# A change to a kernel

A Trainium2 kernel in raw Bass. Each change is traced through the code before it is run; then its result is given, and at the end why.

## The inputs

From the reference program:

~~~python
kernel_name = 'mk_adj_resnorm_d2_adj_r2_8f942a'
_drawn_inputs = setup_inputs
def setup_inputs(seed: int=0):
    np.random.seed(seed)
    _w = jnp.asarray
    def _rec_inputs():
        import jax
        import jax.numpy as jnp
        _gk = jax.random.key(seed)
        x = -0.000929 + 1 * jax.random.normal(jax.random.fold_in(_gk, 1), (8192, 128), jnp.float32)
        _a = jax.random.bernoulli(jax.random.fold_in(_gk, 2), 0.000244141, (8192, 8192))
        _a = jnp.logical_or(_a, jnp.swapaxes(_a, -1, -2))
        _a = jnp.logical_or(_a, jnp.eye(8192, dtype=bool))
        _af = _a.astype(jnp.float32)
        adj = _af
        return (x, adj)
    x, adj = _rec_inputs()
    def _L0_gnn_setup():
        import jax, jax.numpy as jnp
        import numpy as np
        N = 4096
        F_IN = 128
        H = 2
        DH = 64
        NEG = -1000000000.0
        key = jax.random.key(seed)
        k1, k2, k3, k4, k5 = jax.random.split(key, 5)
        node_features = jax.random.normal(k1, (N, F_IN), dtype=jnp.float32)
        adj = (jax.random.uniform(k2, (N, N)) < 32.0 / N).astype(jnp.float32)
        adj = jnp.maximum(adj, jnp.eye(N, dtype=jnp.float32))
        W = jax.random.normal(k3, (H, F_IN, DH), dtype=jnp.float32) * 0.1
        a_self = jax.random.normal(k4, (H, DH), dtype=jnp.float32) * 0.1
        a_neigh = jax.random.normal(k5, (H, DH), dtype=jnp.float32) * 0.1
        bias = jnp.zeros((H * DH,), dtype=jnp.float32)
        return {'node_features': node_features, 'adj_matrix': adj, 'W': W, 'a_self': a_self, 'a_neigh': a_neigh, 'bias': bias}
    _L0_gnn_all = _L0_gnn_setup()
    _L0_gnn_in = {k: v for k, v in _L0_gnn_all.items() if k in ('W', 'a_self', 'a_neigh', 'bias')}
    del _L0_gnn_all
    def _L1_gnn_setup():
        import jax, jax.numpy as jnp
        import numpy as np
        N, D = (4096, 128)
        EDGE_PROB = 0.005
        COS_EPS = 1e-08
        key = jax.random.key(seed)
        kx, ka = jax.random.split(key)
        x = jax.random.normal(kx, (N, D), dtype=jnp.float32)
        adj = (jax.random.uniform(ka, (N, N)) < EDGE_PROB).astype(jnp.float32)
        return {'t': jnp.float32(0.0), 'x': x, 'adj': adj, 'alpha': jnp.float32(0.5), 'beta': jnp.float32(1.0)}
    _L1_gnn_all = _L1_gnn_setup()
    _L1_gnn_in = {k: v for k, v in _L1_gnn_all.items() if k in ('t', 'alpha', 'beta')}
    del _L1_gnn_all
    return {'x': x, 'adj': adj, 'L0_gnn_W': _L0_gnn_in['W'], 'L0_gnn_a_self': _L0_gnn_in['a_self'], 'L0_gnn_a_neigh': _L0_gnn_in['a_neigh'], 'L0_gnn_bias': _L0_gnn_in['bias'], 'L1_gnn_t': _L1_gnn_in['t'], 'L1_gnn_alpha': _L1_gnn_in['alpha'], 'L1_gnn_beta': _L1_gnn_in['beta']}
def setup_inputs(seed=0):
    import zlib
    import numpy as np
    out = dict(_drawn_inputs(seed))
    spreads = {'L0_gnn_bias': (0.0, 0.1)}
    factors = {}
    for name, (base, spread) in spreads.items():
        noise = np.random.default_rng([zlib.crc32(name.encode()), seed]).standard_normal(out[name].shape)
        drawn = base * np.exp(spread * noise) if base else spread * noise
        out[name] = jnp.asarray(drawn.astype(out[name].dtype))
    for name, factor in factors.items():
        out[name] = (out[name] * factor).astype(out[name].dtype)
    return out
~~~

## The kernel

This version passes the check below. Parts that the changes do not touch are left out, as marked.

~~~python
from contextlib import ExitStack
import concourse.bass as bass
from concourse import mybir
from concourse.alu_op_type import AluOpType as ALU
ACT = mybir.ActivationFunctionType
F32 = mybir.dt.float32
F16 = mybir.dt.float16
I32 = mybir.dt.int32
U32 = mybir.dt.uint32
BF16 = mybir.dt.bfloat16
AX_X = mybir.AxisListType.X
RMAX = bass.bass_isa.ReduceOp.max
P = 128
LN_EPS = 1e-5
NORM_FLOOR = 1e-8
SPLIT = 4096.0
def graph_layers_kernel(nc, x, adj, W, a_self, a_neigh, bias, t_in, alpha, beta, out):
    N, D = x.shape
    H, _, DH = W.shape
    NT = N // P
    GB = 4
    GW = GB * P
    NG = N // GW
    CJ = 4
    RING = 4
    CYC = CJ * RING
    TURNS = NT // CYC
    WC = D + H
    VC = 3 * WC + 1
    XC = 2 * D + 2
    DC = 2 * D
    AC = DC + D + 1
    AHEAD = 3
    SB = 4
    NE = 4
    NH = 4
    QT = 4
    NQ = NT // QT
    BITS = 16
    WPT = P // BITS
    NW = NT * WPT
    LEVELS = 3
    SLOTS = 16
    SELF = SLOTS
    ROW = D + 2
    STEPS = (8, 10, 12, SLOTS)
    NGB = 2 * QT
    DQ = 4
    NDQ = 4
    LINKS0 = 52
    LINKS1 = 12
    LINKS_A, LINKS_B = 17, 8
    assert NW <= 512 and NGB * (NT // NGB) == NT
    assert D == P and H * DH == D and NG * GW == N and TURNS * CYC == NT and NG % 2 == 0
    adj_chunks = adj.rearrange("(c t p) (g w) -> g c p t w", t=CJ, p=P, w=GW)
    scratch = nc.dram_tensor("scratch_rows", (N, ROW), F32, kind="Internal").ap()
# ... lines 57 to 59 left out
    with ExitStack() as ctx:
        def sb(name, shape, dt):
            return ctx.enter_context(nc.sbuf_tensor(name, shape, dt))
        def sem(name):
            return ctx.enter_context(nc.semaphore(name))
        psum = ctx.enter_context(nc.psum_tensor("psum", [P, 8, 512], F32))
# ... lines 66 to 69 left out
        TABLE = NT * (VC + 1) // 2
        arena = sb("arena", [P, TABLE + N], F32)
        V = arena[:, 0:TABLE].bitcast(BF16).rearrange("p (t c) -> p t c", c=VC + 1)
# ... lines 73 to 75 left out
        LISTS = NGB * SLOTS * ROW
        rows = arena[:, 0:LISTS].rearrange("p (b s c) -> p b s c", b=NGB, s=SLOTS)
        at = [LISTS]
        def carve(n, dt=F32):
            at[0] += n
            assert LISTS >= TABLE and at[0] <= TABLE + N
            piece = arena[:, at[0] - n:at[0]]
            return piece if dt == F32 else piece.bitcast(dt)
# ... lines 84 to 93 left out
        G = wide[:].rearrange("p (t c) -> p t c", c=WC)
        xsplit = wide[:].bitcast(F16)[:, 0:NT * XC].rearrange("p (t c) -> p t c", c=XC)
        PROD = SLOTS * D
        prod = [wide[:, i * PROD:(i + 1) * PROD].rearrange("p (s d) -> p s d", d=D) for i in range(2)]
        DIAG = DQ * P
# ... lines 99 to 101 left out
        SL = QT * (SLOTS + 1)
# ... lines 103 to 130 left out
        counts = sb("counts", [P, NT + 1], F32)
        most = sb("most", [P, NT + 1], F32)
        steps = sb("steps", [P, NT + 1], I32)
        due = sb("due", [P, NT], F32)
        due_i = sb("due_i", [P, NT], I32)
        degree = sb("degree", [P, NT], F32)
        node_q = sb("node_q", [P, GB], F32)
        sm = sb("sm", [P, 40], F32)
        shorts = sm[:, 38:39]
        smax, negmax = sm[:, 0:H], sm[:, 2:2 + H]
        alpha_t, beta_t = sm[:, 4:5], sm[:, 5:6]
        neg_beta, neg_abs, c0 = sm[:, 6:7], sm[:, 7:8], sm[:, 8:9]
        beta_scale, sig, neg_sig, n_c0, sig_s = sm[:, 9:10], sm[:, 10:11], sm[:, 11:12], sm[:, 12:13], sm[:, 13:14]
        mean, ss, var, rstd, nn = (sm[:, 16 + 4 * i:20 + 4 * i] for i in range(5))
        gmax = sm[:, 36:36 + H]
        dx_f = (ta, tb)
        unit_f = (tc[:], u[:, :, 0:D])
        rden = sb("rden", [P, GB, H], F32)
        mhalf = sb("mhalf", [P, GB], F32)
        x_in = [sem(f"x_in{k}") for k in range(4)]
        w_in = sem("w_in")
        a_in = sem("a_in")
        bias_in = sem("bias_in")
        ab_in = sem("ab_in")
        chunk_in = [sem(f"chunk_in{s}") for s in range(RING)]
        chunk_free = sem("chunk_free")
        consts = sem("consts")
        ids_ready = sem("ids_ready")
        wx_ready = sem("wx_ready")
        xT_ps = sem("xT_ps")
        xT_sb = sem("xT_sb")
        h_ps = sem("h_ps")
        h_sb = sem("h_sb")
        smax_ready = sem("smax_ready")
        gmax_ready = sem("gmax_ready")
        negmax_ready = sem("negmax_ready")
        e_ready = sem("e_ready")
        eh_ready = sem("eh_ready")
        part_hi = sem("part_hi")
        rest1 = sem("rest1")
        part_mid = sem("part_mid")
        table_ready = sem("table_ready")
        scal_ready = sem("scal_ready")
        scal_exp = sem("scal_exp")
        sums_ready = sem("sums_ready")
        sums_free = sem("sums_free")
        elu_in = sem("elu_in")
        elu_exp = sem("elu_exp")
        var_ready = sem("var_ready")
        rstd_ready = sem("rstd_ready")
        norm_in = sem("norm_in")
        norm_pow = sem("norm_pow")
        x1_ready = sem("x1_ready")
        words_ready = sem("words_ready")
        words_free = sem("words_free")
        words_sb = sem("words_sb")
        words_used = sem("words_used")
        rows_ready = sem("rows_ready")
        rows_stored = sem("rows_stored")
        x1_hi = sem("x1_hi")
        x1_lo = sem("x1_lo")
        all_norms = sem("all_norms")
        unit_f32 = sem("unit_f32")
        unit_ps = sem("unit_ps")
        unit_hi_ready = sem("unit_hi_ready")
        unit_ready = sem("unit_ready")
        dx_f32 = sem("dx_f32")
        dx_hi_ready = sem("dx_hi_ready")
        dx_ready = sem("dx_ready")
        total_ps = sem("total_ps")
        total_read = sem("total_read")
        score_ps = sem("score_ps")
        score_exp = sem("score_exp")
        edge_ready = sem("edge_ready")
        hi_ready = sem("hi_ready")
        lo_ready = sem("lo_ready")
        split_free = sem("split_free")
        acc_ready = sem("acc_ready")
        diff_summed = sem("diff_summed")
        u_free = sem("u_free")
        att_copied = sem("att_copied")
        out_ready = sem("out_ready")
        stored = sem("stored")
        row_free = sem("row_free")
        dis_ready = sem("dis_ready")
        dve_chain = sem("dve_chain")
        dve_chain1 = sem("dve_chain1")
        wait_carrier = sem("wait_carrier")
        counted = sem("counted")
        counts_max = sem("counts_max")
        chosen = sem("chosen")
        gather_start = sem("gather_start")
        gathered = [sem(f"gathered{i}") for i in range(NGB)]
        index_ready = sem("index_ready")
        index_used = sem("index_used")
        cos_ready = sem("cos_ready")
        cos_exp = sem("cos_exp")
        coef_ready = sem("coef_ready")
        diag_ready = sem("diag_ready")
        diag_used = sem("diag_used")
        tile_done = sem("tile_done")
        total32_ps = sem("total32_ps")
        total32_read = sem("total32_read")
        near_read = sem("near_read")
        g_var = sem("g_var")
        g_rstd = sem("g_rstd")
        g_out = sem("g_out")
        g_stored = sem("g_stored")
        g_out_free = sem("g_out_free")
        acc = psum[:, 0:GB, :]
        block = ctx.enter_context(nc.Block())
        @block.sync
        def _(sp):
            sp.dma_start(Wx[:, 0:D].rearrange("p (h d) -> p h d", h=H),
                         W.rearrange("h f d -> f h d")).then_inc(w_in, 16)
            sp.dma_start(a_bc[:], a_neigh.rearrange("h d -> (h d)").partition_broadcast(P)).then_inc(a_in, 16)
            sp.dma_start(alpha_t, alpha.rearrange("a b -> (a b)").partition_broadcast(P)).then_inc(ab_in, 16)
            sp.dma_start(beta_t, beta.rearrange("a b -> (a b)").partition_broadcast(P)).then_inc(ab_in, 16)
            for k in range(4):
                sp.dma_start(nodes[:, k * (NT // 4):(k + 1) * (NT // 4), 0:D], x_quarters[k]).then_inc(x_in[k], 16)
            sp.wait_ge(wx_ready, 1)
            sp.dma_start(bias_bc[:], bias.partition_broadcast(P)).then_inc(bias_in, 16)
            def load_chunks(layer):
                with sp.Fori(0, NG) as g:
                    with sp.Fori(0, TURNS) as turn:
                        for s in range(RING):
                            sp.wait_ge(chunk_free, layer * NG * TURNS * RING + (g * TURNS + turn) * RING + s + 1)
                            sp.dma_start(ring[:, s], adj_chunks[g, turn * RING + s]).then_inc(chunk_in[s], 16)
            load_chunks(0)
            sp.wait_ge(chosen, 1)
            dense = sp.value_load(steps[0:1, NT:NT + 1], min_val=0, max_val=1)
            with sp.If(dense > 0):
                load_chunks(1)
            with sp.Else():
                with sp.Fori(0, NQ) as q:
                    sp.wait_ge(g_out, q + 1)
                    sp.dma_start(out_groups[q], tb[:]).then_inc(g_stored, 16)
                    sp.wait_ge(g_stored, q * 16 + 16)
                    sp.sem_inc(g_out_free, 1)
            sp.nop()
        @block.gpsimd
        def _(pool):
            pool.memset(mhalf[:], -0.5).then_inc(consts, 1)
            pool.memset(ones16[:], 1.0).then_inc(consts, 1)
            pool.memset(zeros[:], 0.0).then_inc(consts, 1)
            pool.memset(ident[:], 0.0).then_inc(consts, 1)
            pool.wait_ge(consts, 4)
            pool.affine_select(out=ident[:], in_=ident[:], compare_op=ALU.not_equal, fill=1.0, base=0,
                               pattern=[[-1, P]], channel_multiplier=1).then_inc(consts, 1)
            pool.memset(bits[:], 0.0).then_inc(consts, 1)
            for r in range(BITS):
                pool.wait_ge(consts, 6 + r)
                pool.affine_select(out=bits[:], in_=bits[:], compare_op=ALU.not_equal, fill=float(2 ** r), base=-r,
                                   pattern=[[-BITS, WPT]], channel_multiplier=1).then_inc(consts, 1)
            pool.iota(due_i[:], pattern=[[P, NT]], base=1, channel_multiplier=1).then_inc(ids_ready, 1)
            pool.wait_ge(smax_ready, 1)
            pool.partition_all_reduce(gmax, smax, P, RMAX).then_inc(gmax_ready, 1)
            with pool.Fori(0, NG) as g:
                tiles = bass.ds(g * GB, GB)
                pool.wait_ge(var_ready, g + 1)
                pool.tensor_tensor(rstd, var, mhalf[:, 0:GB], ALU.pow).then_inc(rstd_ready, 1)
                pool.tensor_tensor(dis[:, tiles], deg[:, tiles], mhalf[:, 0:GB], ALU.pow).then_inc(dis_ready, 1)
                pool.wait_ge(norm_in, g + 1)
                pool.tensor_tensor(rnorm[:, tiles], norm2[:, tiles], mhalf[:, 0:GB], ALU.pow).then_inc(norm_pow, 1)
            pool.wait_ge(counted, 1)
            pool.partition_all_reduce(most[:], counts[:], P, RMAX).then_inc(counts_max, 1)
            pool.wait_ge(chosen, 1)
            dense = pool.value_load(steps[0:1, NT:NT + 1], min_val=0, max_val=1)
            with pool.If(dense > 0):
                with pool.Fori(0, NQ // 2) as q2:
                    for b in range(2):
                        tiles = bass.ds((q2 * 2 + b) * QT, QT)
                        pool.wait_ge(unit_ps, q2 * 2 + 1)
                        pool.tensor_tensor(unit_f[b], nodes[:, tiles, 0:D],
                                           rnorm[:, tiles].unsqueeze(2).broadcast_to([P, QT, D]),
                                           ALU.mult).then_inc(unit_f32, 1)
                with pool.Fori(0, NG) as g:
                    pool.wait_ge(var_ready, g + NG + 1)
                    pool.tensor_tensor(rstd, var, mhalf[:, 0:GB], ALU.pow).then_inc(rstd_ready, 1)
                    pool.wait_ge(out_ready, g + 1)
                    pool.dma_start(out_groups[g], tb[:]).then_inc(stored, 16)
                    pool.wait_ge(stored, g * 16 + 16)
                    pool.sem_inc(row_free, 1)
                pool.wait_ge(stored, 16 * NG)
            with pool.Else():
                def gather(q, half):
                    pool.wait_ge(index_ready, q + 1)
                    for b in range(QT):
                        def take(s):
                            c = b * SLOTS + s
                            pool.indirect_dma_start(
                                rows[:, half * QT + b, s, :], None, scratch,
                                bass.IndirectOffsetOnAxis(ap=index_q[:, half, c:c + 1], axis=0),
                                bounds_check=N - 1, oob_is_err=False).then_inc(gathered[half * QT + b], 16)
                        taken = pool.value_load(steps[0:1, bass.ds(q * QT + b, 1)], min_val=STEPS[0], max_val=SLOTS)
                        for s in range(STEPS[0]):
                            take(s)
                        for lo, hi in zip(STEPS, STEPS[1:]):
                            with pool.If(taken > lo):
                                for s in range(lo, hi):
                                    take(s)
                        pool.nop()
                def near_pow(q):
                    pool.wait_ge(g_var, q + 1)
                    pool.tensor_tensor(rstd, var, mhalf[:, 0:GB], ALU.pow).then_inc(g_rstd, 1)
                pool.wait_ge(rows_stored, 16 * NG)
                pool.wait_ge(gather_start, 1)
                gather(0, 0)
                gather(1, 1)
                with pool.Fori(0, NQ // 2 - 1) as q2:
                    for half in range(2):
                        pool.wait_ge(diag_used, (q2 * 2 + half + 1) * QT * SLOTS // DQ + NDQ)
                        gather(q2 * 2 + half + 2, half)
                        near_pow(q2 * 2 + half)
                near_pow(NQ - 2)
                near_pow(NQ - 1)
            pool.nop()
        @block.scalar
        def _(act):
            with act.Fori(0, NQ // 2) as q2:
                act.wait_ge(h_ps, q2 * 2 + 1)
                for b in range(2):
                    act.wait_ge(xT_ps, q2 * 2 + b + 1)
                    act.activation(xT[:, b, :], psum[:, b, :], ACT.Copy).then_inc(xT_sb, 1)
            act.wait_ge(scal_ready, 1)
            act.activation(c0, neg_abs, ACT.Exp).then_inc(scal_exp, 1)
            act.activation(sig, alpha_t, ACT.Exp, scale=-1.0).then_inc(scal_exp, 1)
            act.wait_ge(negmax_ready, 1)
            for h in range(H):
                act.activation(G[:, :, D + h], G[:, :, D + h], ACT.Exp, bias=negmax[:, h:h + 1]).then_inc(e_ready, 1)
            for k in range(TURNS):
                tiles = slice(k * CYC, (k + 1) * CYC)
                act.wait_ge(eh_ready, k + 1)
                act.activation(V[:, tiles, 0:WC], G[:, tiles, :], ACT.Copy).then_inc(part_hi, 1)
                act.wait_ge(rest1, k + 1)
                act.activation(V[:, tiles, WC:2 * WC], G[:, tiles, :], ACT.Copy).then_inc(part_mid, 1)
            with act.Fori(0, NG) as g:
                tiles = bass.ds(g * GB, GB)
                act.wait_ge(sums_ready, g + 1)
                act.wait_ge(words_used, g + 1)
                for b in range(GB):
                    act.activation(words[:, b, 0:NW], psum[:, GB + b, 0:NW], ACT.Copy).then_inc(words_free, 1)
                act.wait_ge(elu_in, g + 1)
                act.activation(tb[:], tb[:], ACT.Exp).then_inc(elu_exp, 1)
                act.wait_ge(rows_ready, g + 1)
                act.dma_start(scratch_groups[g], nodes[:, tiles, :]).then_inc(rows_stored, 16)
            act.wait_ge(chosen, 1)
            dense = act.value_load(steps[0:1, NT:NT + 1], min_val=0, max_val=1)
            def exp_scores(bank, n):
                act.wait_ge(score_ps, n + 1)
                act.activation(psum[:, GB + bank, :], psum[:, GB + bank, :], ACT.Exp, bias=neg_abs,
                               scale=beta_scale).then_inc(score_exp, 1)
            with act.If(dense > 0):
                with act.Fori(0, NQ) as q:
                    tiles = bass.ds(q * QT, QT)
                    act.activation(xsplit[:, tiles, 0:D], nodes[:, tiles, 0:D], ACT.Copy,
                                   scale=SPLIT).then_inc(x1_hi, 1)
                with act.Fori(0, NQ // 2) as q2:
                    for b in range(2):
                        q = q2 * 2 + b
                        act.wait_ge(dx_f32, q + 1)
                        act.activation(dx[:, bass.ds(q * QT, QT), 0:D], dx_f[b][:], ACT.Copy,
                                       scale=SPLIT).then_inc(dx_hi_ready, 1)
                        act.wait_ge(unit_ps, q + 2)
                        act.activation(unit_hi[:, bass.ds(q * QT * P, QT * P)], psum[:, GB + b, :], ACT.Copy,
                                       scale=SPLIT).then_inc(unit_hi_ready, 1)
                exp_scores(0, 0)
                with act.Fori(0, NG) as g:
                    with act.Fori(0, TURNS) as turn:
                        base = act.snap((g * TURNS + turn) * CYC)
                        for k in range(CYC):
                            exp_scores((k + 1) % SB, base + k + 1)
                            act.wait_ge(edge_ready, base + k + 2)
                            act.wait_ge(split_free, base + k + 1)
                            act.activation(edge_hi[:, k % NH, :], edge[:, k % NE, :], ACT.Copy).then_inc(hi_ready, 1)
                    act.wait_ge(diff_summed, g + 2)
                    act.wait_ge(u_free, g + 1)
                    act.activation(u[:, :, 0:D + 1], acc[:, :, DC:AC], ACT.Copy).then_inc(att_copied, 1)
            with act.Else():
                def near_weights(q, half):
                    act.wait_ge(cos_ready, q + 1)
                    act.activation(weight, cosine, ACT.Exp, bias=neg_abs, scale=beta_t).then_inc(cos_exp, 1)
                    act.wait_ge(coef_ready, q + 1)
                    for d in range(QT * SLOTS // DQ):
                        act.wait_ge(diag_used, q * (QT * SLOTS // DQ) + d + 1)
                        b, s = divmod(d * DQ, SLOTS)
                        for k in range(DQ):
                            last = act.activation(diag[d % NDQ][:, k, :], ident[:], ACT.Copy,
                                                  scale=coef[half][:, b, s + k:s + k + 1])
                        last.then_inc(diag_ready, 1)
                with act.Fori(0, NQ // 2) as q2:
                    for half in range(2):
                        near_weights(q2 * 2 + half, half)
            act.nop()
        @block.tensor
        def _(pe):
            pe.sem_inc(chunk_free, RING)
            pe.sem_inc(sums_free, GB)
            pe.sem_inc(words_free, GB)
            pe.sem_inc(diag_used, NDQ)
            pe.sem_inc(near_read, 2)
            pe.sem_inc(split_free, NH)
            for start in (h_ps, unit_ps, unit_ready, dx_ready, diff_summed, att_copied, edge_ready, lo_ready, row_free,
                          words_used, g_out_free):
                pe.sem_inc(start, 1)
            pe.wait_ge(consts, 6 + BITS)
            pe.wait_ge(wx_ready, 1)
            for q2 in range(NQ // 2):
                pe.wait_ge(x_in[q2 // 2], 16)
                for b in range(2):
                    for t in range(QT):
                        last = nc.tensor.transpose(psum[:, b, t * P:(t + 1) * P], nodes[:, (q2 * 2 + b) * QT + t, 0:D],
                                                   ident[:])
                    last.then_inc(xT_ps, 1)
                if q2:
                    pe.wait_ge(h_sb, q2 * 2)
                for b in range(2):
                    pe.wait_ge(xT_sb, q2 * 2 + b + 1)
                    for t in range(QT):
                        c = (t % 2) * 256
                        last = nc.tensor.matmul(psum[:, 2 + 2 * b + t // 2, c:c + WC],
                                                xT[:, b, t * P:(t + 1) * P], Wx[:], start=True, stop=True)
                    last.then_inc(h_ps, 1)
            pe.wait_ge(h_sb, NQ)
            def sweep(bank, cols, first):
                return nc.tensor.matmul(psum[:, bank, 0:cols], zeros[:, 0:P], zeros[:, 0:cols],
                                        start=first, stop=not first, skip_group_check=True)
            def neighbour_sums(g, turn, first):
                pe.wait_ge(table_ready, turn + 1)
                for s in range(RING):
                    pe.wait_ge(chunk_in[s], (g * TURNS + turn + 1) * 16)
                    for b in range(GB):
                        if first and s == 0:
                            pe.wait_ge(sums_free, g * GB + b + 1)
                            pe.wait_ge(words_free, g * GB + b + 1)
                        for t in range(CJ):
                            adj_ji = ring_bf[:, s, t, b * P:(b + 1) * P, 1]
                            nc.tensor.matmul(psum[:, b, 0:VC], adj_ji, V[:, turn * CYC + s * CJ + t, 0:VC],
                                             start=first and s == 0 and t == 0, stop=False, skip_group_check=True)
                            last = nc.tensor.matmul(psum[:, GB + b, bass.ds((turn * CYC + s * CJ + t) * WPT, WPT)],
                                                    adj_ji, bits[:], start=True, stop=True, skip_group_check=True)
                    last.then_inc(chunk_free, 1)
            with pe.Fori(0, NG) as g:
                neighbour_sums(g, 0, True)
                with pe.Fori(1, TURNS) as turn:
                    neighbour_sums(g, turn, False)
                for b in range(GB):
                    last = sweep(b, VC, False)
                last.then_inc(sums_ready, 1)
            pe.wait_ge(chosen, 1)
            dense = pe.value_load(steps[0:1, NT:NT + 1], min_val=0, max_val=1)
            with pe.If(dense > 0):
                pe.wait_ge(x1_lo, NG)
                pe.wait_ge(sums_free, NG * GB + GB)
                sweep(0, D, True)
                with pe.Fori(0, NQ) as q:
                    for t in range(QT):
                        for part in (0, D + 1):
                            nc.tensor.matmul(psum[:, 0, 0:D], ones16[:], xsplit[:, q * QT + t, part:part + D],
                                             start=False, stop=False, skip_group_check=True)
                sweep(0, D, False).then_inc(total_ps, 1)
                with pe.Fori(0, NQ // 2) as q2:
                    pe.wait_ge(unit_ready, q2 * 2 + 1)
                    for b in range(2):
                        pe.wait_ge(unit_f32, q2 * 2 + b + 1)
                        for t in range(QT):
                            last = nc.tensor.transpose(psum[:, GB + b, t * P:(t + 1) * P], unit_f[b][:, t, :], ident[:])
                        last.then_inc(unit_ps, 1)
                pe.wait_ge(unit_ready, NQ + 1)
                pe.wait_ge(dx_ready, NQ + 1)
                pe.wait_ge(total_read, 1)
                def scores(bank, tile, group):
                    hi_j, lo_j = (part[:, bass.ds(tile * P, P)] for part in (unit_hi, unit_lo))
                    hi_i, lo_i = (part[:, bass.ds(group * GW, GW)] for part in (unit_hi, unit_lo))
                    nc.tensor.matmul(psum[:, GB + bank, :], hi_j, hi_i, start=True, stop=False)
                    nc.tensor.matmul(psum[:, GB + bank, :], hi_j, lo_i, start=False, stop=False)
                    nc.tensor.matmul(psum[:, GB + bank, :], lo_j, hi_i, start=False, stop=True).then_inc(score_ps, 1)
                for n in range(AHEAD):
                    scores(n, n, 0)
                with pe.Fori(0, NG) as g:
                    pe.wait_ge(diff_summed, g + 1)
                    pe.wait_ge(att_copied, g + 1)
                    for b in range(GB):
                        sweep(b, AC, True)
                    with pe.Fori(0, TURNS) as turn:
                        base = pe.snap((g * TURNS + turn) * CYC)
                        next_turn = pe.snap((turn + 1) % TURNS)
                        next_group = pe.snap((g + (turn + 1) // TURNS) % NG)
                        for s in range(RING):
                            pe.wait_ge(chunk_in[s], (g * TURNS + turn + NG * TURNS + 1) * 16)
                            for t in range(CJ):
                                k = s * CJ + t
# ... lines 523 to 570 left out
        def _(dve):
            v = nc.vector
            class Chain:
                def __init__(self, sem):
                    self.sem, self.base, self.n = sem, 0, 0
                def start(self, base):
                    self.base, self.n = base, 0
                def __call__(self, ins, settle=False):
                    self.n += 1
                    ins.then_inc(self.sem, 1)
                    dve.wait_ge(self.sem, self.base + self.n)
                    if settle:
                        settled()
            def settled():
                dve.sem_inc(wait_carrier, 1)
            link = Chain(dve_chain)
            def per_tile(ap):
                return ap.unsqueeze(2).broadcast_to([P, GB, D])
            def all_tiles(ap):
                return ap.unsqueeze(1).broadcast_to([P, GB, D])
# ... lines 591 to 613 left out
            def times_e(k):
                tiles = slice(k * CYC, (k + 1) * CYC)
                h_view = G[:, tiles, 0:D].rearrange("p t (h d) -> p t h d", h=H)
                v.tensor_tensor(h_view, h_view, G[:, tiles, D:WC].unsqueeze(3).broadcast_to([P, CYC, H, DH]),
                                ALU.mult).then_inc(eh_ready, 1)
# ... lines 619 to 634 left out
            FIRST = link.n
            def centre(y, link, done):
                link(v.tensor_reduce(mean, y, AX_X, ALU.add))
                link(v.tensor_scalar(mean, mean, -1.0 / D, None, ALU.mult))
                link(v.tensor_tensor(ta[:], y, per_tile(mean), ALU.add))
                link(v.tensor_tensor(tb[:], ta[:], ta[:], ALU.mult))
                link(v.tensor_reduce(ss, tb[:], AX_X, ALU.add))
                v.tensor_scalar(var, ss, 1.0 / D, LN_EPS, ALU.mult, ALU.add).then_inc(done, 1)
# ... lines 643 to 710 left out
            def counts_deg(tiles):
                return degree[:, tiles]
            def dense_layer():
# ... lines 714 to 722 left out
                    for b in range(2):
                        q = q2 * 2 + b
                        tiles = bass.ds(q * QT, QT)
                        v.tensor_tensor(dx_f[b][:], nodes[:, tiles, 0:D],
                                        dis[:, tiles].unsqueeze(2).broadcast_to([P, QT, D]), ALU.mult).then_inc(dx_f32, 1)
                    for b in range(2):
                        q = q2 * 2 + b
                        tiles = bass.ds(q * QT, QT)
                        cols = bass.ds(q * QT * P, QT * P)
                        dve.wait_ge(dx_hi_ready, q + 1)
                        v.scalar_tensor_tensor(out=dx[:, tiles, D:DC], in0=dx_f[b][:], scalar=SPLIT, in1=dx[:, tiles, 0:D],
                                               op0=ALU.mult, op1=ALU.subtract).then_inc(dx_ready, 1)
                        dve.wait_ge(unit_hi_ready, q + 1)
                        v.scalar_tensor_tensor(out=unit_lo[:, cols], in0=psum[:, GB + b, :], scalar=SPLIT,
                                               in1=unit_hi[:, cols], op0=ALU.mult,
                                               op1=ALU.subtract).then_inc(unit_ready, 1)
                dve.wait_ge(total_ps, 1)
                v.tensor_scalar(total_bc[:], psum[:, 0, 0:D], c0, None, ALU.mult).then_inc(total_read, 1)
                dve.wait_ge(total_read, 1)
                dve.wait_ge(unit_ready, NQ + 1)
                dve.sem_inc(u_free, 1)
                link1 = Chain(dve_chain1)
                with dve.Fori(0, NG) as g:
                    with dve.Fori(0, TURNS) as turn:
                        base = dve.snap((g * TURNS + turn) * CYC)
                        def masked(k):
                            if k % CJ == 0:
                                dve.wait_ge(chunk_in[k // CJ], (g * TURNS + turn + NG * TURNS + 1) * 16)
                            if k == 0 or k >= NE:
                                dve.wait_ge(lo_ready, base + max(k - NE + 1, 0) + 1)
                            dve.wait_ge(score_exp, base + k + 1)
                            v.scalar_tensor_tensor(out=edge[:, k % NE, :], in0=psum[:, GB + k % SB, :], scalar=c0,
                                                   in1=ring[:, k // CJ, k % CJ, :], op0=ALU.subtract,
                                                   op1=ALU.mult).then_inc(edge_ready, 1)
                        masked(0)
                        for k in range(CYC):
                            if k + 1 < CYC:
                                masked(k + 1)
                            dve.wait_ge(hi_ready, base + k + 1)
                            v.tensor_tensor(edge_lo[:, k % NH, :], edge[:, k % NE, :], edge_hi[:, k % NH, :],
                                            ALU.subtract).then_inc(lo_ready, 1)
                    link1.start(dve.snap(g * LINKS1))
                    tiles = bass.ds(g * GB, GB)
                    dve.wait_ge(acc_ready, g + 1)
                    v.tensor_reduce(ta[:], acc[:, :, 0:DC].rearrange("p b (k c) -> p b c k", k=2), AX_X,
                                    ALU.add).then_inc(diff_summed, 1)
                    dve.wait_ge(att_copied, g + 2)
                    link1(v.tensor_scalar(nn, u[:, :, D], n_c0, None, ALU.add))
                    link1(v.reciprocal(nn, nn))
                    v.tensor_scalar(mean, dis[:, tiles], 1.0 / SPLIT, None, ALU.mult)
                    link1(v.tensor_scalar(nn, nn, sig_s, None, ALU.mult))
                    dve.wait_ge(row_free, g + 1)
                    v.tensor_tensor(tb[:], u[:, :, 0:D], all_tiles(total_bc[:]), ALU.add).then_inc(u_free, 1)
                    dve.wait_ge(u_free, g + 2)
                    link1(v.tensor_tensor(tb[:], tb[:], per_tile(nn), ALU.mult))
                    dve.wait_ge(diff_summed, g + 2)
                    link1(v.tensor_tensor(ta[:], ta[:], per_tile(mean), ALU.mult))
                    link1(v.tensor_tensor(ta[:], ta[:], tb[:], ALU.add))
                    link1(v.scalar_tensor_tensor(out=tc[:], in0=nodes[:, tiles, 0:D], scalar=neg_sig, in1=ta[:],
                                                op0=ALU.mult, op1=ALU.add))
                    centre(tc[:], link1, var_ready)
                    dve.wait_ge(rstd_ready, g + NG + 1)
                    v.tensor_tensor(tb[:], ta[:], per_tile(rstd), ALU.mult).then_inc(out_ready, 1)
                    assert link1.n == LINKS1, link1.n
            def gathered_layer():
                v.memset(rows[:, :, STEPS[0]:, :], 0.0)
                v.memset(ones32, 1.0).then_inc(gather_start, 1)
                near = Chain(dve_chain1)
                def next_index(q, half):
                    v.tensor_copy(index_q[:, half, :].rearrange("p (b s) -> p b s", s=SLOTS),
                                  index[:, bass.ds(q * QT, QT), :]).then_inc(index_ready, 1)
                def coefficients(q, half, base):
                    near.start(base)
                    tiles = bass.ds(q * QT, QT)
                    bufs = slice(half * QT, (half + 1) * QT)
                    c17 = coef[half]
                    for b in range(QT):
                        reach = dve.value_load(due_i[0:1, bass.ds(q * QT + b, 1)], min_val=16 * STEPS[0],
                                               max_val=16 * SLOTS * NT // NGB)
                        dve.wait_ge(gathered[half * QT + b], reach)
                        near(v.tensor_tensor(prod[b % 2], rows[:, half * QT + b, :, 0:D],
                                             nodes[:, q * QT + b, 0:D].unsqueeze(1).broadcast_to([P, SLOTS, D]),
                                             ALU.mult))
                        ins = v.tensor_reduce(cosine[:, b, 0:SLOTS], prod[b % 2], AX_X, ALU.add)
                    near(ins)
                    near(v.tensor_tensor(cosine[:, :, 0:SLOTS], cosine[:, :, 0:SLOTS], rows[:, bufs, :, D], ALU.mult))
                    near(v.tensor_tensor(cosine[:, :, SELF], norm2[:, tiles], rnorm[:, tiles], ALU.mult))
                    v.tensor_tensor(cosine, cosine, per_slot(rnorm[:, tiles]), ALU.mult).then_inc(cos_ready, 1)
                    near(v.tensor_tensor(hop[:, :, 0:SLOTS], rows[:, bufs, :, D + 1], is_slot[:, tiles, 0:SLOTS],
                                         ALU.mult))
                    near(v.tensor_scalar(hop[:, :, SELF], dis[:, tiles], 1.0, None, ALU.mult))
                    near(v.tensor_tensor(hop, hop, per_slot(dis[:, tiles]), ALU.mult))
                    dve.wait_ge(cos_exp, q + 1)
                    near(v.scalar_tensor_tensor(out=weight, in0=weight, scalar=c0, in1=is_slot[:, tiles, :],
                                                op0=ALU.subtract, op1=ALU.mult))
                    share = quotient[:, half, :]
                    near(v.tensor_reduce(share, weight, AX_X, ALU.add))
                    near(v.tensor_scalar(share, share, n_c0, None, ALU.add))
                    near(v.reciprocal(share, share))
                    near(v.tensor_scalar(share, share, sig, None, ALU.mult))
                    near(v.tensor_tensor(weight, weight, per_slot(share), ALU.mult))
                    near(v.tensor_tensor(c17, weight, hop, ALU.add))
                    v.tensor_scalar(c17[:, :, SELF], c17[:, :, SELF], sig, None, ALU.subtract).then_inc(coef_ready, 1)
                    assert near.n == LINKS_A, near.n
                def finish(q, half, base):
                    near.start(base)
                    tiles = bass.ds(q * QT, QT)
                    dve.wait_ge(g_out_free, q + 1)
                    near(v.tensor_tensor(ta[:], nodes[:, tiles, 0:D], per_tile(coef[half][:, :, SELF]), ALU.mult))
                    near(v.tensor_tensor(tb[:], all_tiles(total_bc[:]), per_tile(quotient[:, half, :]), ALU.mult))
                    near(v.tensor_tensor(ta[:], ta[:], tb[:], ALU.add))
                    dve.wait_ge(diag_used, q * (QT * SLOTS // DQ) + QT * SLOTS // DQ + NDQ)
                    v.tensor_tensor(tc[:], ta[:], psum[:, half * QT:(half + 1) * QT, 0:D], ALU.add)\
                     .then_inc(near_read, 1)
                    dve.wait_ge(near_read, q + 3)
                    centre(tc[:], near, g_var)
                    dve.wait_ge(g_rstd, q + 1)
                    v.tensor_tensor(tb[:], ta[:], per_tile(rstd), ALU.mult).then_inc(g_out, 1)
                    assert near.n == LINKS_B, near.n
                def per_slot(ap):
                    return ap.unsqueeze(2).broadcast_to([P, QT, SLOTS + 1])
                next_index(0, 0)
                next_index(1, 1)
                dve.wait_ge(total32_ps, 1)
                v.tensor_scalar(total_bc[:], psum[:, 7, 0:D], c0, None, ALU.mult).then_inc(total32_read, 1)
                dve.wait_ge(total32_read, 1)
                LINKS_AB = LINKS_A + LINKS_B
                coefficients(0, 0, 0)
                next_index(2, 0)
                with dve.Fori(0, NQ // 2 - 1) as q2:
                    for half in range(2):
                        q = q2 * 2 + half
                        base = dve.snap(q * LINKS_AB + LINKS_A)
                        coefficients(q + 1, 1 - half, base)
                        next_index((q + 3) % NQ, 1 - half)
                        finish(q, half, base + LINKS_A)
                base = (NQ - 2) * LINKS_AB + LINKS_A
                coefficients(NQ - 1, 1, base)
                finish(NQ - 2, 0, base + LINKS_A)
                finish(NQ - 1, 1, base + LINKS_AB)
            dve.wait_ge(bias_in, 16)
            v.memset(is_slot[:, :, SELF], 1.0)
            with dve.Fori(0, NG) as g:
                tiles = bass.ds(g * GB, GB)
                link.start(dve.snap(g * LINKS0 + FIRST))
                quotient_and_norm(g, tiles)
                v.tensor_copy(node_q[:], node_id[:, tiles])
                dve.wait_ge(norm_pow, g + 1)
                dve.wait_ge(dis_ready, g + 1)
                v.tensor_scalar(rnorm[:, tiles], rnorm[:, tiles], 1.0 / NORM_FLOOR, None,
                                ALU.min).then_inc(rows_ready, 1)
                list_neighbours(g, tiles)
                assert link.n == LINKS0, link.n
            link.start(NG * LINKS0 + FIRST)
            link(v.scalar_tensor_tensor(out=due[:], in0=counts[:, 0:NT], scalar=1.0, in1=degree[:], op0=ALU.add,
                                        op1=ALU.not_equal))
            v.tensor_reduce(counts[:, NT:NT + 1], due[:], AX_X, ALU.max).then_inc(counted, 1)
            dve.wait_ge(counts_max, 1)
            slots, flag = most[:, 0:NT], steps[:, NT:NT + 1]
            link(v.tensor_scalar(due[:], slots, float(STEPS[0]), float(STEPS[1] - STEPS[0]), ALU.is_gt, ALU.mult))
            link(v.tensor_scalar(due[:], due[:], float(STEPS[0]), None, ALU.add))
            for lo, hi, more in zip(STEPS[1:], STEPS[2:], (counts, degree)):
                link(v.tensor_scalar(more[:, 0:NT], slots, float(lo), float(hi - lo), ALU.is_gt, ALU.mult))
                link(v.tensor_tensor(due[:], due[:], more[:, 0:NT], ALU.add))
            v.tensor_copy(steps[:, 0:NT], due[:])
            v.tensor_copy(flag, most[:, NT:NT + 1])
            link(v.tensor_scalar(due[:], due[:], 16.0, None, ALU.mult))
            for t in range(NGB, NT, NGB):
                link(v.tensor_tensor(due[:, t:t + NGB], due[:, t:t + NGB], due[:, t - NGB:t], ALU.add))
            v.tensor_copy(due_i[:], due[:]).then_inc(chosen, 1)
            dve.wait_ge(chosen, 1)
            dense = dve.value_load(steps[0:1, NT:NT + 1], min_val=0, max_val=1)
            with dve.If(dense > 0):
                dense_layer()
            with dve.Else():
                gathered_layer()
            dve.nop()
_INS = ['x', 'adj', 'L0_gnn_W', 'L0_gnn_a_self', 'L0_gnn_a_neigh', 'L0_gnn_bias', 'L1_gnn_t', 'L1_gnn_alpha',
        'L1_gnn_beta']
def kernel(**inputs):
    import numpy as _np
    import concourse.bacc as _bacc
    from concourse import mybir as _mybir
    from concourse.bass_utils import run_bass_kernel_spmd as _run
    nc = _bacc.Bacc("TRN2", target_bir_lowering=False, num_devices=1)
    arrays, args = {}, []
    for name in _INS:
        a = _np.ascontiguousarray(inputs[name])
        if a.size == 1:
            a = a.reshape(1, 1)
        arrays[f"in_{name}_dram"] = a
        args.append(nc.dram_tensor(f"in_{name}_dram", a.shape, _mybir.dt.from_np(a.dtype), kind="ExternalInput").ap())
    out = nc.dram_tensor("out_0_dram", inputs["x"].shape, F32, kind="ExternalOutput").ap()
    graph_layers_kernel(nc, *args, out)
    r = _run(nc, [arrays], core_ids=[0])
    return r.results[0]["out_0_dram"]
~~~

## The check

Each version is built for the chip and then run in the instruction-level simulator with its race detector on. The run must end, and the outputs must be finite and agree with the reference within bounds. A version can fail by a data race, a semaphore race, a deadlock, NaN or inf, wrong values, a read of memory that it has not written, or a refusal by the build. The simulator fills memory that was never written with NaN and refuses most reads of bytes that still belong to an earlier tile. The race detector takes semaphore waits and drains, with what follows from them, as order. Queue order serves between TensorE's matmuls and transposes, except in the row-tile case below; on another engine it does not order a compute instruction's write after an earlier compute instruction's read, whatever the distance. It also counts as data races, when nothing orders them, two engines on one PSUM bank and 32-partition quadrant, reads included; two matmuls from different row tiles of one tiling mode into one bank and quadrant; and two Pool instructions in which different Q7 cores both read or both write the same 16 partitions, the cores being counted from each operand's start partition. A wait on an engine's compute instruction covers its earlier compute instructions. Most reads of SBUF or PSUM bytes last written under another tensor's name are refused, padding included.

## Change 1, to the kernel above

~~~diff
--- before.py
+++ after.py
@@ -294,6 +294,7 @@
                 pool.tensor_tensor(rnorm[:, tiles], norm2[:, tiles], mhalf[:, 0:GB], ALU.pow).then_inc(norm_pow, 1)
             pool.wait_ge(counted, 1)
             pool.partition_all_reduce(most[:], counts[:], P, RMAX).then_inc(counts_max, 1)
+            pool.wait_ge(rows_stored, 16 * NG)
             pool.wait_ge(chosen, 1)
             dense = pool.value_load(steps[0:1, NT:NT + 1], min_val=0, max_val=1)
             with pool.If(dense > 0):
@@ -333,7 +334,6 @@
                 def near_pow(q):
                     pool.wait_ge(g_var, q + 1)
                     pool.tensor_tensor(rstd, var, mhalf[:, 0:GB], ALU.pow).then_inc(g_rstd, 1)
-                pool.wait_ge(rows_stored, 16 * NG)
                 pool.wait_ge(gather_start, 1)
                 gather(0, 0)
                 gather(1, 1)
@@ -885,7 +885,7 @@
                 link(v.tensor_scalar(more[:, 0:NT], slots, float(lo), float(hi - lo), ALU.is_gt, ALU.mult))
                 link(v.tensor_tensor(due[:], due[:], more[:, 0:NT], ALU.add))
             v.tensor_copy(steps[:, 0:NT], due[:])
-            v.tensor_copy(flag, most[:, NT:NT + 1])
+            v.memset(flag, 1)
             link(v.tensor_scalar(due[:], due[:], 16.0, None, ALU.mult))
             for t in range(NGB, NT, NGB):
                 link(v.tensor_tensor(due[:, t:t + NGB], due[:, t:t + NGB], due[:, t - NGB:t], ALU.add))
~~~

### Trace

1. The hunks, in order.
 - Pool gains `pool.wait_ge(rows_stored, 16 * NG)` between the `counts_max` reduction and `pool.wait_ge(chosen, 1)`. Only semaphore `rows_stored` is involved.
 - Pool's sparse branch loses the same wait before `gather_start`.
 - On VectorE, `v.tensor_copy(flag, most[:, NT:NT + 1])` becomes `v.memset(flag, 1)`. Column NT of `steps` (I32, [128,1], SBUF) is no longer data-dependent.

2. Sizes: N=8192, D=128, so NT=64, NG=16, NQ=16, TURNS=4, CYC=16.

3. Can the earlier wait lock? `rows_stored` comes from `act.dma_start(scratch_groups[g], ...).then_inc(rows_stored, 16)` after `rows_ready >= g+1`. The first trip gives 16, the eighth 128, the last 256 = 16*16. `rows_ready` follows `norm_pow` and `dis_ready`, which Pool supplied in its NG loop before the new wait. `chosen` needs `counts_max`, issued by Pool above the wait. No cycle forms.

4. Does the sparse branch lose an order? The wait precedes the If on the same Pool queue, so every gather is still issued after 256, the full count.

5. Is the flag legal and published? It is a 4-byte VectorE write to SBUF, and an integer 1 into I32 meets `min_val=0, max_val=1`. It precedes `v.tensor_copy(due_i[:], due[:]).then_inc(chosen, 1)`, and a wait on that instruction covers earlier ones. All five engines wait `chosen` before `value_load`, so each sees 1: `chosen` closes it. `most[:, NT:NT + 1]` merely goes unread.

6. Every engine now takes the dense branch, whatever the graph. Is it an equivalent computation or a stub? It reloads adjacency, computes scores from all pairs, masks them with `ring`, and stores `out_groups[g]`. It is a full second layer. Its details need tracing.

7. SP: `load_chunks(1)` begins at chunk_free 16*4*4+1 = 257. Layer 0 gives 256 plus the starting RING=4, so 260 admits the first four loads. Consumers wait `(g*TURNS + turn + 64 + 1)*16`: 1040 at first, 2048 at last, matching 128 loads per slot. PE's second-layer increments of `chunk_free` are left out.

8. Preparation: Pool waits `unit_ps >= q2*2+1`, seeded 1, and PE adds 2 per trip. Trip 0 waits 1, trip 4 waits 9, trip 7 waits 15. PE transposes into banks 4 and 5 wait `unit_ready >= q2*2+1`; VectorE adds 2 after its PSUM reads, which wait on ScalarE's `unit_hi_ready`. Bank readers are thus serial. Scores wait `unit_ready >= 17`. The start of VectorE's preparation loop, in `dense_layer`, is left out.

9. Do score counts run short? ScalarE's last call needs `score_ps >= 16*64+1 = 1025`. PE primes AHEAD=3 and computes wrapped `next_turn`/`next_group`; the emission itself is partly left out, but one score per step would give 1027.

10. Edge ring: `edge_ready` starts at 1; ScalarE waits base+k+2, meaning mask k is finished. `lo_ready` starts at 1; `masked(k)` for k=4 waits base+2, meaning lo 0 is done, which itself waited hi 0. At k=15 it waits base+13, lo 11 done. The slot reuse is ordered for both readers.

11. Group end: `diff_summed` starts at 1, and ScalarE waits g+2, reached after VectorE's reduction. `att_copied` starts at 1; PE waits g+1 and VectorE g+2. `u_free` gets one from VectorE, ScalarE waits g+1, VectorE g+2. For g=0,7,15 these are met in sequence, and bank reads alternate VectorE, ScalarE, PE. `acc_ready`'s producer is left out.

12. Does LINKS1=12 agree? Links on nn are three, tb one, ta two, tc one, and `centre` five: 12. The Pool reciprocal root waits `var_ready >= g+17`, last 32. `row_free` starts at 1, and VectorE's g+1 holds tb until store g-1 completes; tb is stored after `out_ready`.

13. Values: is fp16 in range? A layer-normalised row of 128 values is bounded near 11.3, times 4096 about 46,000, below fp16's 65,504. The low parts restore the rounding.

14. Did the dense branch formerly leave scratch stores unwaited? The hoisted wait now completes them before Pool enters it. Pool also ends on `stored >= 256`, so outputs land.

15. Weighing: the edit itself is ordered. The riskiest new access is the five-engine read of the constant flag, closed by `chosen`. Residual risk lies in the newly exercised dense branch, partly left out, and its length; printed counts agree. A pass is forecast.

Verdict before the run: it passes the check (chance of passing: 80 in 100).

### Result

The version passed the check.

## Why change 1 passed

A near version failed with a semaphore race:

~~~text
SemaphoreRace: The program ends on core 0 but no engine of the core is ordered after these semaphore increments. Wait for each on core 0 before the program ends (a plain Pool drain also waits for Pool's own DMAs):
  semaphore $145 rows_stored: Activation (I-1723) (incremented it to 16), Activation (I-1723) (incremented it to 32), Activation (I-1723) (incremented it to 48), 12 more, and last Activation (I-1723) (incremented it to 256)
~~~

From that version to this one:

~~~diff
--- before.py
+++ after.py
@@ -295,4 +295,5 @@
             pool.wait_ge(counted, 1)
             pool.partition_all_reduce(most[:], counts[:], P, RMAX).then_inc(counts_max, 1)
+            pool.wait_ge(rows_stored, 16 * NG)
             pool.wait_ge(chosen, 1)
             dense = pool.value_load(steps[0:1, NT:NT + 1], min_val=0, max_val=1)
@@ -334,5 +335,4 @@
                     pool.wait_ge(g_var, q + 1)
                     pool.tensor_tensor(rstd, var, mhalf[:, 0:GB], ALU.pow).then_inc(g_rstd, 1)
-                pool.wait_ge(rows_stored, 16 * NG)
                 pool.wait_ge(gather_start, 1)
                 gather(0, 0)
~~~

With `v.memset(flag, 1)` every engine takes its `dense > 0` branch. ScalarE's earlier loop still sends sixteen stores, `act.dma_start(scratch_groups[g], nodes[:, tiles, :]).then_inc(rows_stored, 16)`, taking `rows_stored` to 256. This is the easiest place to break: the printed dense code reads no scratch row, so it has no data reason of its own to wait for those stores.

The rule comes from the message: some engine must be ordered after each DMA's increment before the program ends. In the near version the only printed `pool.wait_ge(rows_stored, 16 * NG)` stands in Pool's `Else`, which is now skipped, and the message lists the increments from 16 to 256 as unordered. This version puts the wait before `pool.wait_ge(chosen, 1)`, so Pool passes 256 on either branch.

The wait cannot lock: the stores depend on `rows_ready`, whose Pool inputs `norm_pow` and `dis_ready` are issued before it, and nothing printed in that ScalarE loop waits on a later Pool instruction.

In the starting kernel the flag came from the data. Its `Else` held the wait; its `If` did not, so a dense graph there would likely meet the same message (not run).

The DMA page of the Trainium skill makes the full completion count the evidence that data has landed, so 16 * 16 = 256 is the right value.

On a chip. No chip run of this version is shown, and a pass in the simulator leaves that open.

The trace in hindsight. The forecast was right. Step 14 decided it: it asks whether the dense branch left the scratch stores unwaited and closes that on the hoisted wait; step 3 shows the wait cannot lock. Step 14 does not state the end-of-program rule.

Step 11 is false in "bank reads alternate VectorE, ScalarE, PE": PE writes those banks with `sweep(b, AC, True)` and TensorE cannot read PSUM. Step 15 is false in calling the flag read "The riskiest new access": the exposed place was the `rows_stored` increments on the dense path.

Steps 7, 8, 9 and 11 rested partly on left-out lines, as they said. Step 13's layer-normalised rows rest on left-out lines without saying so. The pass settles, in the simulator, their doubts about the dense branch's counts and values.

To carry over. When a change fixes or moves a branch condition, check that each semaphore raised by a DMA before the branch is still waited for on the path now taken, even if that path never uses the data.
